# Splitting the destination-value gather so its first chunks run ahead of the edge-row gather, with new thresholds on the shared ring semaphores

A Trainium2 kernel in raw Bass, reviewed for correctness before it was run.

## The reference

~~~python
import numpy as np
import jax
import jax.numpy as jnp
def _softmax(x, axis=-1):
    return jax.nn.softmax(x, axis=axis)
def _gelu(x):
    return jax.nn.gelu(x, approximate=True)
def _silu(x):
    return jax.nn.silu(x)
def _sigmoid(x):
    return jax.nn.sigmoid(x)
def _layernorm(x, axis=-1, eps=1e-05):
    m = jnp.mean(x, axis=axis, keepdims=True)
    v = jnp.var(x, axis=axis, keepdims=True)
    return (x - m) / jnp.sqrt(v + eps)
def _scatter_add(tgt, idx, src, axis=0):
    return tgt.at[idx].add(src)
def _segment_sum(src, seg, n):
    return jax.ops.segment_sum(src, seg, n)
kernel_name = 'mk_gnn_preln_d2_gnn_r64_608392'
def setup_inputs(seed: int=0):
    np.random.seed(seed)
    _w = jnp.asarray
    def _rec_inputs():
        import jax
        import jax.numpy as jnp
        _gk = jax.random.key(seed)
        x = -0.0005121 + 1.001 * jax.random.normal(jax.random.fold_in(_gk, 1), (100000, 64), jnp.float32)
        src = jax.random.randint(jax.random.fold_in(_gk, 2), (25000,), 0, 100000, jnp.int32)
        dst = jnp.minimum((100000 * jax.random.uniform(jax.random.fold_in(_gk, 3), (25000,)) ** 2.0).astype(jnp.int32), 99999)
        _o = jnp.argsort(dst, stable=True)
        src = src[_o]
        dst = dst[_o]
        edge_attr_3 = 0.000438201 + 0.99985 * jax.random.normal(jax.random.fold_in(_gk, 12), (25000, 3), jnp.float32)
        edge_weight = jax.random.uniform(jax.random.fold_in(_gk, 14), (25000,), jnp.float32, 0.0, 0.999999)
        return (x, src, dst, edge_attr_3, edge_weight)
    x, src, dst, edge_attr_3, edge_weight = _rec_inputs()
    def _L0_gnn_setup():
        import jax, jax.numpy as jnp
        import numpy as np
        N_NODES = 50000
        N_EDGES = 500000
        FEAT = 64
        HEADS = 4
        key = jax.random.key(seed)
        ks = jax.random.split(key, 8)
        x = jax.random.normal(ks[0], (N_NODES, FEAT), jnp.float32)
        edge_index = jax.random.randint(ks[1], (2, N_EDGES), 0, N_NODES)
        edge_vec = jax.random.normal(ks[2], (N_EDGES, 3), jnp.float32)
        edge_len = jax.random.uniform(ks[3], (N_EDGES,), jnp.float32)
        w_proj = jax.random.normal(ks[4], (HEADS, FEAT, FEAT), jnp.float32) / np.float32(np.sqrt(FEAT))
        xav = np.float32(np.sqrt(6.0 / (HEADS + FEAT)))
        radial_score = jax.random.uniform(ks[5], (HEADS, FEAT), jnp.float32, -xav, xav)
        tangential_score = jax.random.uniform(ks[6], (HEADS, FEAT), jnp.float32, -xav, xav)
        radial_distance_scale = jnp.array(1.0, jnp.float32)
        w_out = jax.random.normal(ks[7], (FEAT, FEAT), jnp.float32) / np.float32(np.sqrt(FEAT))
        return {'x': x, 'edge_index': edge_index, 'edge_vec': edge_vec, 'edge_len': edge_len, 'w_proj': w_proj, 'radial_score': radial_score, 'tangential_score': tangential_score, 'radial_distance_scale': radial_distance_scale, 'w_out': w_out}
    _L0_gnn_all = _L0_gnn_setup()
    _L0_gnn_in = {k: v for k, v in _L0_gnn_all.items() if k in ('w_proj', 'radial_score', 'tangential_score', 'radial_distance_scale', 'w_out')}
    del _L0_gnn_all
    def _L1_gnn_setup():
        import jax, jax.numpy as jnp
        import numpy as np
        N_NODES = 100000
        N_EDGES = 18750
        HID = 64
        N_LAYERS = 3
        GAMMA = -0.45
        ZETA = 1.05
        key = jax.random.key(seed)
        ks = jax.random.split(key, 8)
        s = 0.05
        return {'features': jax.random.normal(ks[0], (N_NODES, HID), jnp.float32), 'nb_W': jax.random.normal(ks[1], (N_LAYERS, HID, HID), jnp.float32) * s, 'nb_b': jnp.zeros((N_LAYERS, HID), jnp.float32), 'self_W': jax.random.normal(ks[2], (N_LAYERS, HID, HID), jnp.float32) * s, 'self_b': jnp.zeros((N_LAYERS, HID), jnp.float32), 'att1_W': jax.random.normal(ks[3], (N_LAYERS, 2 * HID, HID), jnp.float32) * s, 'att1_b': jnp.zeros((N_LAYERS, HID), jnp.float32), 'att2_W': jax.random.normal(ks[4], (N_LAYERS, HID, 1), jnp.float32) * s, 'att2_b': jnp.zeros((N_LAYERS, 1), jnp.float32), 'row': jax.random.randint(ks[5], (N_EDGES,), 0, N_NODES, jnp.int32), 'col': jax.random.randint(ks[6], (N_EDGES,), 0, N_NODES, jnp.int32)}
    _L1_gnn_all = _L1_gnn_setup()
    _L1_gnn_in = {k: v for k, v in _L1_gnn_all.items() if k in ('nb_W', 'nb_b', 'self_W', 'self_b', 'att1_W', 'att1_b', 'att2_W', 'att2_b')}
    del _L1_gnn_all
    return {'x': x, 'src': src, 'dst': dst, 'edge_attr_3': edge_attr_3, 'edge_weight': edge_weight, 'L0_gnn_w_proj': _L0_gnn_in['w_proj'], 'L0_gnn_radial_score': _L0_gnn_in['radial_score'], 'L0_gnn_tangential_score': _L0_gnn_in['tangential_score'], 'L0_gnn_radial_distance_scale': _L0_gnn_in['radial_distance_scale'], 'L0_gnn_w_out': _L0_gnn_in['w_out'], 'L1_gnn_nb_W': _L1_gnn_in['nb_W'], 'L1_gnn_nb_b': _L1_gnn_in['nb_b'], 'L1_gnn_self_W': _L1_gnn_in['self_W'], 'L1_gnn_self_b': _L1_gnn_in['self_b'], 'L1_gnn_att1_W': _L1_gnn_in['att1_W'], 'L1_gnn_att1_b': _L1_gnn_in['att1_b'], 'L1_gnn_att2_W': _L1_gnn_in['att2_W'], 'L1_gnn_att2_b': _L1_gnn_in['att2_b']}
def reference(x, src, dst, edge_attr_3, edge_weight, L0_gnn_w_proj, L0_gnn_radial_score, L0_gnn_tangential_score, L0_gnn_radial_distance_scale, L0_gnn_w_out, L1_gnn_nb_W, L1_gnn_nb_b, L1_gnn_self_W, L1_gnn_self_b, L1_gnn_att1_W, L1_gnn_att1_b, L1_gnn_att2_W, L1_gnn_att2_b):
    import jax
    import jax.numpy as jnp
    def _L0_gnn_ref(x, edge_index, edge_vec, edge_len, w_proj, radial_score, tangential_score, radial_distance_scale, w_out):
        import jax, jax.numpy as jnp
        import numpy as np
        N_NODES = 50000
        N_EDGES = 500000
        FEAT = 64
        HEADS = 4
        sender, receiver = (edge_index[0], edge_index[1])
        num_nodes = x.shape[0]
        proj = jnp.einsum('nf,hfg->nhg', x, w_proj)
        delta = proj[sender] - proj[receiver]
        radial_logits = jnp.einsum('ehf,hf->eh', delta, radial_score) - radial_distance_scale * edge_len[:, None]
        tangential_logits = jnp.einsum('ehf,hf->eh', delta, tangential_score)
        def seg_softmax_msg(logits):
            m = jax.ops.segment_max(logits, receiver, num_segments=num_nodes)
            e = jnp.exp(logits - m[receiver])
            s = jax.ops.segment_sum(e, receiver, num_segments=num_nodes)
            alpha = e / s[receiver]
            return jax.ops.segment_sum(alpha[:, :, None] * delta, receiver, num_segments=num_nodes)
        out = seg_softmax_msg(radial_logits) + seg_softmax_msg(tangential_logits)
        out = out.mean(axis=1)
        out = jnp.nan_to_num(out)
        return x + out @ w_out
    def _L1_gnn_ref(features, nb_W, nb_b, self_W, self_b, att1_W, att1_b, att2_W, att2_b, row, col):
        import jax, jax.numpy as jnp
        import numpy as np
        N_NODES = 100000
        N_EDGES = 18750
        HID = 64
        N_LAYERS = 3
        GAMMA = -0.45
        ZETA = 1.05
        n = features.shape[0]
        x = features
        out = features
        for l in range(N_LAYERS):
            f1 = jax.nn.relu(x[row] @ nb_W[l] + nb_b[l])
            f2 = jax.nn.relu(x[col] @ self_W[l] + self_b[l])
            h = jax.nn.relu(jnp.concatenate([f1, f2], axis=1) @ att1_W[l] + att1_b[l])
            log_alpha = (h @ att2_W[l] + att2_b[l])[:, 0]
            mask = jnp.clip(jax.nn.sigmoid(log_alpha) * (ZETA - GAMMA) + GAMMA, 0.0, 1.0)
            rowsum = jax.ops.segment_sum(mask, row, num_segments=n) + 1e-06
            d_inv_sqrt = jnp.clip(rowsum ** (-0.5), 0.0, 10.0)
            vals = mask * d_inv_sqrt[row] * d_inv_sqrt[col]
            x = jax.ops.segment_sum(vals[:, None] * x[col], row, num_segments=n)
            out = out + x
        return out
    edge_index = jnp.stack([src, dst])
    h = jnp.maximum(_layernorm(x, axis=-1), 0.0)
    x = x + _L0_gnn_ref(h, edge_index, edge_attr_3, edge_weight, L0_gnn_w_proj, L0_gnn_radial_score, L0_gnn_tangential_score, L0_gnn_radial_distance_scale, L0_gnn_w_out)
    h = jnp.maximum(_layernorm(x, axis=-1), 0.0)
    x = x + _L1_gnn_ref(h, L1_gnn_nb_W, L1_gnn_nb_b, L1_gnn_self_W, L1_gnn_self_b, L1_gnn_att1_W, L1_gnn_att1_b, L1_gnn_att2_W, L1_gnn_att2_b, src, dst)
    return x
_drawn_inputs = setup_inputs
def setup_inputs(seed=0):
    import zlib
    import numpy as np
    out = dict(_drawn_inputs(seed))
    spreads = {'L1_gnn_nb_b': (0.0, 0.8),
     'L1_gnn_self_b': (0.0, 0.8),
     'L1_gnn_att1_b': (0.0, 0.8),
     'L1_gnn_att2_b': (0.0, 0.311)}
    factors = {'edge_weight': 8.0,
     'L0_gnn_radial_score': 3.219,
     'L0_gnn_tangential_score': 3.19,
     'L1_gnn_self_W': 2.755}
    for name, (base, spread) in spreads.items():
        noise = np.random.default_rng([zlib.crc32(name.encode()), seed]).standard_normal(out[name].shape)
        drawn = base * np.exp(spread * noise) if base else spread * noise
        out[name] = jnp.asarray(drawn.astype(out[name].dtype))
    for name, factor in factors.items():
        out[name] = (out[name] * factor).astype(out[name].dtype)
    return out
~~~

## The kernel before

This version passed the check below.

Parts that the change does not touch are left out, as marked.

~~~python
from contextlib import ExitStack
import numpy as np
import concourse.bass as bass
from concourse import mybir
F32 = mybir.dt.float32
BF16 = mybir.dt.bfloat16
I32 = mybir.dt.int32
ALU = mybir.AluOpType
ACT = mybir.ActivationFunctionType
AX = mybir.AxisListType
ds = bass.ds
P = 128
N, F = 100000, 64
E = 25000
HEADS, LAYERS = 4, 3
H8 = 2 * HEADS
GAMMA, ZETA = -0.45, 1.05
LN_EPS = 1e-5
TE = 126
CARRY = TE
T = 200
HT = T // 2
SLOTS = T * TE
C = 4
NCH = T // C
RING = 5
DEEP = 24
ROWF = 2 * F + 1
GRP = 5
NG = T // GRP
EP_ = 125
PAIRS_IN = 2 * 16 * T // RING
ROWS_IN = PAIRS_IN + 16 * T // RING
SORT = 32768
SW = SORT // P
HALF = N // 2
OFFSET = 1 << 23
FLIP = -2147483648 + 32767
NOWHERE = 2.0e6
FAR = 1.0e6
T1 = 196
SL1 = T1 * P
RB1 = SL1 // 256
NC1 = T1 // C
USE_DST, USE_PUT, USE_POS = 0, 1, 2
LOW = -1.0e38
HUGE = 3.4028234663852886e38
HC = 8
KC = T // HC
SCAN = KC * TE
RW = 8
DCH = 96
DB = NCH
DA = DCH - DB
TAILP = (N - P * RW * DCH) // (2 * RW)
assert P * RW * DCH + 2 * RW * TAILP == N
def build(nc, a, out):
    ctx = ExitStack()
    with ctx:
        def sb(name, shape, dt=F32):
            return ctx.enter_context(nc.sbuf_tensor(name, shape, dt))
        def sem(name):
            return ctx.enter_context(nc.semaphore(name))
        def dram(name, shape, dt=F32):
            return nc.dram_tensor(name, shape, dt, kind="Internal").ap()
        def at(ap, offset, pattern):
            return bass.AP(tensor=ap.tensor, offset=offset, ap=pattern)
        key_d = dram("keys", (2, SORT))
        e_d = dram("edge_rows", (E, ROWF))
        dstf_d = dram("dst_float", (E, 1))
        NTROW = 128 + T * 128 + 128
        node_d = dram("tile_nodes", (2, NTROW))
        flag_d = dram("tile_flags", (2, 2, T))
        pos_d = dram("position_of", (N, 1))
        x1_d = dram("x_after_layer0", (N, F))
        xt_d = [dram(f"layer_rows{l}", (SL1, F)) for l in range(2)]
# ... lines 77 to 84 left out
        S = regs[:, :].bitcast(BF16).rearrange("p (t e) -> p t e", e=P)
# ... lines 86 to 91 left out
        KA, KB = b1[:, 0:512], b1[:, 512:1024]
        NI = b1[:, 1024:1536].bitcast(I32)
        NF = b1[:, 1536:2048]
        EI = b1[:, 2048:2560].bitcast(I32)
        T1t, T2t = b1[:, 2560:3072], b1[:, 3072:3584]
        SG = b1[:, 4352:4368]
        PI = b1[:, 4368:4369].bitcast(I32)
        PB = b1[:, 4369:4376].bitcast(I32)
        TR = b1[0:HT, 4400:4400 + 512].bitcast(I32)
# ... lines 101 to 105 left out
        ND = ndf[:, 0:254].rearrange("r (q j) -> r q j", j=127)
# ... lines 107 to 109 left out
        NE = b1[0:HT, 9080:9080 + 252].rearrange("r (q j) -> r q j", j=126)
        NLt = b1[0:HT, 9600:9602]
        FUt = b1[0:HT, 9602:9604]
        NX = ndf[0:RB1, 254:512]
        NXr = b2[0:RB1, 2000:2258]
        EX, EXr = b2[0:RB1, 2300:2556], b2[0:RB1, 2600:2856]
        NP, EP = b2[0:RB1, 2900:3158], b2[0:RB1, 3200:3456]
        SC, SN = b2[0:RB1, 3500:3756], b2[0:RB1, 3800:4056]
        FULL = b2[0:RB1, 4060:4061]
        N48 = b2[0:RB1, 4061:4062]
        SMB = b2[0:RB1, 4100:4228].bitcast(BF16)
        PIX = [b2[0:RB1, 4300 + k * RB1:4300 + (k + 1) * RB1] for k in range(2)]
        PADT = b1[0:1, 9700:9828]
        INIT = b1[0:100, 10000:11000]
        node = [sb("node0", [P, T])]
        scat_i = [sb(f"scat_i{o}", [P, n_], I32) for o, n_ in enumerate((T, T1))]
        own_i = sb("own_i", [P, T1], I32)
        far_i = sb("far_i", [P, T1], I32)
# ... lines 128 to 131 left out
        G = sb("G", [P, 2, C, 2, F])
        XC = sb("XC", [P, 2, C, 2, F])
        SQ = sb("SQ", [P, 2, C, 2, F])
        VS = sb("VS", [P, 2, C, F])
        TS = sb("TS", [P, 2, C, F])
# ... lines 137 to 141 left out
        GR = regs[:, 0:DEEP * 8 * F].rearrange("p (r c d f) -> p r c d f", c=C, d=2, f=F)
        ROW = b2[:, 6000:6000 + 2 * C * ROWF].rearrange("p (b c f) -> p b c f", b=2, f=ROWF)
        DT = [regs[0:F + 1, k * GRP * P:(k + 1) * GRP * P] for k in range(2)]
        SE = sb("SE", [P, T, 2])
        Zs = [t_[:, :, :, :, :].rearrange("p b c d f -> p (b c d f)").rearrange("p (c h f) -> p c h f", c=C, f=F) for t_ in (G, XC)]
        ZTs = [SQ[:, :, :, :, :].rearrange("p b c d f -> p (b c d f)"), den[:, 1024:2048]]
        LGP = regs[:, 9480:9480 + T * H8]
        BT = den[:, 3200:4000].rearrange("p (t h) -> p t h", h=HEADS)
        NB = [den[:, k * 512:(k + 1) * 512].rearrange("p (t e) -> p t e", e=P) for k in range(2)]
        STg = [den[:, 2048 + k * 512:2560 + k * 512].rearrange("p (t e) -> p t e", e=P) for k in range(2)]
        IDS = den[0:64, 0:SCAN + 2]
        SQn = den[0:64, 0:SCAN]
        SAME = regs[0:64, 0:SCAN + 1]
        NEG = regs[0:64, 3160:3160 + SCAN + 1]
        SL = regs[0:64, 6320:6320 + SCAN]
        SP_ = regs[0:64, 9480:9480 + SCAN]
# ... lines 158 to 160 left out
        FLS = den[0:F, 4000:4400].rearrange("f (t k) -> f t k", k=2)
        AF, AB, BF_, BB = [den[0:F, k * 200:(k + 1) * 200] for k in range(4)]
        CF = den[0:F, 1024:1424].rearrange("f (k t) -> f k t", k=2)
        CT = den[0:HT, 1424:1680].rearrange("r (q f) -> r q f", f=F)
        FLB = [sb(f"FLB{o}", [F, 2, T]) for o in range(1)]
# ... lines 166 to 170 left out
        TAB = regs[:, 9500:9884].bitcast(BF16).rearrange("p (k j) -> p k j", k=3)
        four = lambda ap: ap.rearrange("p c d f -> p (c d) f")
        LR = [[regs[:, 6400 + b * 768 + n_ * 256:6656 + b * 768 + n_ * 256].rearrange("p (k f) -> p k f", f=F) for n_ in range(3)] for b in range(2)]
        LR.append([four(G[:, 0, 2:4]), four(G[:, 1, 2:4]), four(XC[:, 0, 2:4])])
# ... lines 175 to 177 left out
        QI = [regs[:, 11880 + k * T1:11880 + (k + 1) * T1].bitcast(I32) for k in range(3)]
        far_r = regs[:, 12468:12468 + T1]
        ER = regs[0:RB1, 12670:12798].bitcast(BF16).rearrange("r (q j) -> r q j", q=2)
        FT = [den[:, b * 256:(b + 1) * 256] for b in range(2)]
        F12 = [den[:, 512 + b * 512:1024 + b * 512] for b in range(2)]
        HH = [den[:, 1536 + b * 256:1792 + b * 256] for b in range(2)]
        RB = [XC[:, b, 0:2].rearrange("p c d f -> p (c d f)").bitcast(BF16) for b in range(2)]
        OH = [SQ[:, b, 0:2].rearrange("p c d f -> p (c d f)").bitcast(BF16) for b in range(2)]
        PICK = [den[:, 1024 + k * 256:1280 + k * 256] for k in range(C)]
        Z = [den[:, 2048 + b * 256:2304 + b * 256].rearrange("p (k f) -> p k f", f=F) for b in range(2)]
        MR, PF, PB_, MT, DEGR = [den[0:RB1, 2560 + k * 256:2816 + k * 256] for k in range(5)]
        B1, B2, CARF, CARB = [den[0:1, 3840 + k * 100:3840 + k * 100 + RB1] for k in range(4)]
        X2 = den[0:1, 4240:4242]
        SUM = [G[:, b, 0:2].rearrange("p c d f -> p (c d) f") for b in range(2)]
        link, linkR, full, A1, A2r = [sb(n_, [1, RB1]) for n_ in ("link", "linkR", "full", "both_full", "both_fullR")]
        CR2 = sb("CR2", [1, 2])
        crossB = sb("crossB", [P, 1])
# ... lines 195 to 204 left out
        SWAP = sb("SWAP", [P, P])
# ... lines 206 to 218 left out
        bank = [ctx.enter_context(nc.psum_tensor(f"bank{i}", [P, 512], F32)) for i in range(8)]
# ... lines 220 to 244 left out
        def flat8(t_, b):
            return t_[:, b].rearrange("p c d f -> p (c d f)")
        def pair_major(t_):
            return t_[:, 0:T1].rearrange("p (c h q) -> p q h c", q=2, h=2)
        def by_pair(t_):
            return t_.rearrange("p (q h) f -> p q h f", h=2)
        def by_half(t_):
            return t_.rearrange("p (h q) f -> p q h f", h=2)
        def early(c):
            return isinstance(c, int) and c < 2
        def tiles(c, shift=0):
            return slice(c * C + shift, c * C + shift + C) if isinstance(c, int) else ds(c * C + shift, C)
        def one(c, k):
            return slice(c * C + k, c * C + k + 1) if isinstance(c, int) else ds(c * C + k, 1)
        def bc(ap, n):
            return ap.unsqueeze(len(ap.shape)).broadcast_to([*ap.shape, n])
        ctx.enter_context(nc.allow_non_contiguous_dma(reason="columns of flags, biases and ends of tiles"))
        block = ctx.enter_context(nc.Block())
        def dense_rows(ap, c):
            if isinstance(c, int):
                return ap[0:P * RW * DCH, :].rearrange("(p c r) f -> c p r f", c=DCH, r=RW)[c]
            return ap[0:P * RW * DCH, :].rearrange("(p c r) f -> c p r f", c=DCH, r=RW)[ds(c, 1)].rearrange("o p r f -> (o p) r f")
        def dense_tail(ap, u):
            return ap[P * RW * DCH:N, :].rearrange("(p u r) f -> u p r f", u=2, r=RW)[u]
        dBuf = list(zip(dX, dC, dQ))
        assert all(len(range(k, DA + 2, 3)) == (DA + 2) // 3 for k in range(3))
        RUN_A, RUN_B = ("da", 0, 0), ("da", DA + 2, (DA + 2) // 3)
        LOOP_A, LOOP_B = ("dl", 0, 0), ("dl", DB, DB // 2)
        def dense_stores(k):
            return len(range(k, DA + 2, 3))
        def dense_first(v, tag, c, k, n, j, buf):
            X_, C_, _ = buf[k]
# ... lines 277 to 284 left out
        def dense_third(v, tag, c, k, n, buf):
            X_, C_, _ = buf[k]
# ... lines 287 to 299 left out
        def dense_sp(sp, tag, src, dst):
            t_ = tag
            def load(c, k, j):
                if j is not None:
                    sp.wait_ge(signal(f"{t_[0]}_out{k}"), (j + t_[2]) * 16)
                if isinstance(c, int) and c >= DA:
                    sp.dma_start(dX[k][0:TAILP], dense_tail(src, c - DA)).then_inc(signal(f"{t_[0]}_in{k}"), 16)
                else:
                    sp.dma_start(dX[k], dense_rows(src, c)).then_inc(signal(f"{t_[0]}_in{k}"), 16)
            def store(c, k):
                sp.wait_ge(signal(f"{t_[0]}_done"), c + (t_[1] + 1))
                if isinstance(c, int) and c >= DA:
                    sp.dma_start(dense_tail(dst, c - DA), dX[k][0:TAILP]).then_inc(signal(f"{t_[0]}_out{k}"), 16)
                else:
                    sp.dma_start(dense_rows(dst, c), dX[k]).then_inc(signal(f"{t_[0]}_out{k}"), 16)
            for c in range(3):
# ... lines 316 to 327 left out
        def dense_dve(v, tag):
            t_, parts = tag, lambda c: P if not isinstance(c, int) or c < DA else TAILP
            dense_first(v, t_, 0, 0, P, 0, dBuf)
            dense_first(v, t_, 1, 1, P, 0, dBuf)
# ... lines 332 to 345 left out
        def dense_act(s_, tag):
            t_, parts = tag, lambda c: P if not isinstance(c, int) or c < DA else TAILP
            dense_square(s_, t_, 0, 0, P, dBuf)
            turns = (DA - 1) // 3
# ... lines 350 to 356 left out
                dense_root(s_, t_, c, c % 3, parts(c), dBuf)
        def pairs_sp(sp):
            for c in range(NCH + 1):
                if c < NCH:
                    b = c % 2
                    if c >= 2:
                        sp.wait_ge(signal(f"dl_out{b}"), 16 * (c // 2))
                    sp.dma_start(dBuf[b][0], dense_rows(a["x"], c + DA)).then_inc(signal(f"dl_in{b}"), 16)
                if c:
                    e, b = c - 1, (c - 1) % 2
                    sp.wait_ge(signal("g_row"), e + 1)
                    sp.dma_start(at(e_d, e * C * ROWF, [[T * ROWF, EP_], [1, C * ROWF]]),
                                 ROW[0:EP_, b].rearrange("p c f -> p (c f)")).then_inc(signal(f"e_out{b}"), 16)
                    sp.wait_ge(signal("dl_done"), e + 1)
                    sp.dma_start(dense_rows(x1_d, e + DA), dBuf[b][0]).then_inc(signal(f"dl_out{b}"), 16)
            for b in range(2):
                sp.wait_ge(signal(f"dl_out{b}"), 16 * (NCH // 2))
        def norm_dve(v, tag, c, b, dtag, buf, rows):
            flat = lambda t_: t_[:, b].rearrange("p c d f -> p (c d) f")
            v.tensor_reduce(stat[:, b, 0], rows, AX.X, ALU.add)
            v.drain()
            v.scalar_tensor_tensor(flat(XC), bc(stat[:, b, 0], F), -1.0 / F, rows, ALU.mult, ALU.add).then_inc(signal(f"{tag}_cen"), 1)
            if c:
                dense_third(v, dtag, c - 1, 1 - b, P, buf)
            v.wait_ge(signal(f"{tag}_sq"), c + 1)
            v.tensor_reduce(stat[:, b, 1], flat(SQ), AX.X, ALU.add).then_inc(signal(f"{tag}_var"), 1)
            dense_first(v, dtag, c, b, P, c // 2, buf)
            v.wait_ge(signal(f"{tag}_std"), c + 1)
            v.reciprocal(stat[:, b, 2], stat[:, b, 2])
            v.drain()
            v.scalar_tensor_tensor(flat(XC), flat(XC), 0.0, bc(stat[:, b, 2], F), ALU.max, ALU.mult)
            v.drain()
        def norm_act(s_, tag, c, b, dtag, buf):
            if c:
                dense_root(s_, dtag, c - 1, 1 - b, P, buf)
            s_.wait_ge(signal(f"{tag}_cen"), c + 1)
            s_.activation(SQ[:, b], XC[:, b], ACT.Square).then_inc(signal(f"{tag}_sq"), 1)
            s_.wait_ge(signal(f"{tag}_var"), c + 1)
            s_.activation(stat[:, b, 2], stat[:, b, 1], ACT.Sqrt, bias=eps_c[:, :], scale=1.0 / F).then_inc(signal(f"{tag}_std"), 1)
            dense_square(s_, dtag, c, b, P, buf)
        def pair_need(c):
            return (32 * C) * (c // RING + 1)
        def rows_need(q):
            return PAIRS_IN + (16 * GRP) * (q // RING + 1)
        def pairs(ap):
            return ap.rearrange("p c f -> p (c f)")
        def build_S_sp(sp, tag, o):
            def step(c, b, j):
                if not early(c):
                    sp.wait_ge(signal(f"{tag}_made{b}"), j)
                off = 128 + c * 512
                src = node_d[o:o + 1, off:off + 512] if isinstance(c, int) else node_d[o:o + 1, ds(off, 512)]
                sp.dma_start(NB[b].rearrange("p t e -> p (t e)"), src.broadcast_to([P, 512])).then_inc(signal(f"{tag}_ids{b}"), 16)
            pipelined(sp, [(0, step)])
        def build_S_dve(v, tag, o):
            def step(c, b, j):
                v.wait_ge(signal(f"{tag}_ids{b}"), (j + 1) * 16)
                v.tensor_tensor(S[:, tiles(c), :], NB[b], bc(node[o][:, tiles(c)], P), ALU.is_equal).then_inc(signal(f"{tag}_made{b}"), 1)
            pipelined(v, [(0, step)])
            v.drain()
            v.tensor_copy(SE[:, :, :], S[:, :, TE:])
            v.drain().then_inc(signal(f"{tag}_S"), 1)
        def carry_dve(v, tag, i=0):
            nl, fu = FLB[0][:, 0, :], FLB[0][:, 1, :]
            m = T - 1
            v.wait_ge(signal(f"{tag}_fl_c"), NCH * (i + 1))
            v.tensor_tensor(AF, nl, fu, ALU.mult)
            v.tensor_tensor(AB[:, 0:m], nl[:, 0:m], fu[:, 1:T], ALU.mult)
            v.tensor_tensor(BF_[:, 0:m], nl[:, 0:m], FLS[:, 0:m, 1], ALU.mult)
            v.tensor_tensor(BB[:, 0:m], nl[:, 0:m], FLS[:, 1:T, 0], ALU.mult)
            v.memset(CF[:, :, :], 0.0)
            v.drain()
            v.tensor_tensor_scan(CF[:, 0, 1:T], AF[:, 0:m], BF_[:, 0:m], 0.0, ALU.mult, ALU.add)
            v.tensor_tensor_scan(CF[:, 1, 0:m][:, ::-1], AB[:, 0:m][:, ::-1], BB[:, 0:m][:, ::-1], 0.0, ALU.mult, ALU.add)
            v.drain().then_inc(signal(f"{tag}_carry"), 1)
            v.wait_ge(signal(f"{tag}_carry_t"), i + 1)
            v.tensor_copy(CT.rearrange("r q f -> r (q f)"), bank[0][0:HT, 0:256]).then_inc(signal(f"{tag}_carry"), 1)
        def carry_pe(pe, tag, i=0):
            pe.wait_ge(signal(f"{tag}_carry"), 2 * i + 1)
            for q in range(4):
                ins = pe.transpose(bank[0][0:HT, q * F:(q + 1) * F], CF[:, q // 2, (q % 2) * HT:(q % 2 + 1) * HT], ident[0:F, 0:F])
            ins.then_inc(signal(f"{tag}_carry_t"), 1)
        def carry_sp(sp, tag, big, i=0):
            sp.wait_ge(signal(f"{tag}_carry"), 2 * i + 2)
            for q in range(4):
                sp.dma_start(big[CARRY + q // 2:CARRY + q // 2 + 1, (q % 2) * HT:(q % 2 + 1) * HT, :], CT[:, q, :]).then_inc(signal(f"{tag}_carried"), 16)
        def L0_sp(sp):
            for h in range(H8):
# ... lines 445 to 448 left out
                sp.dma_start(IDS[rows, SCAN + 1:SCAN + 2], at(node_d, 128 + KC * 128, [[KC * 128, HC], [1, 1]])).then_inc(signal("scan_ids"), 16)
            for n_ in range(2):
                sp.wait_ge(signal("ends_up"), n_ + 1)
                sp.dma_start(crow[0:1, 0:320], ccol[0:64, 0:5]).then_inc(signal("ends_row"), 16)
                sp.wait_ge(signal("carry_row"), n_ + 1)
                sp.dma_start(ccol[0:64, 5:7], carr[0:1, 0:128]).then_inc(signal("carry_col"), 16)
            sp.dma_start(FLB[0][:, :, :], at(flag_d, 0, [[0, F], [1, 2 * T]])).then_inc(signal("flags"), 16)
            sp.wait_ge(signal("alpha_out"), 4)
            build_S_sp(sp, "s0", 0)
            carry_sp(sp, "m", big1)
        def L0_pool(g, top):
            def step(c, b, j):
                g.wait_ge(signal("n_rows"), c + 1)
                g.sem_inc(signal("turn"), 1)
                for k in range(C):
                    g.indirect_dma_start(x1_d, bass.IndirectOffsetOnAxis(ap=idx_s[:, b, k:k + 1], axis=0), G[:, b, k, 0, :], None,
                                         bounds_check=top, oob_is_err=False).then_inc(signal(f"n_out{b}"), 16)
            pipelined(g, [(0, step)])
            for b in range(2):
# ... lines 468 to 475 left out
        def row_carry(v, n_, is_max):
            R = crow[0:1, 0:320].rearrange("o (q k) -> o q k", k=5)
            last, frst, lp, ln_, full = [R[:, :, k] for k in range(5)]
            m = 63
            A_, B_ = carr[0:1, 128:192], carr[0:1, 192:256]
            A2_, B2_ = carr[0:1, 256:320], carr[0:1, 320:384]
            O = carr[0:1, 0:128].rearrange("o (q k) -> o q k", k=2)
            first = LOW if is_max else 0.0
            v.wait_ge(signal("ends_row"), 16 * (n_ + 1))
            v.memset(O, first)
            v.tensor_tensor(A_[:, 0:m], lp[:, 1:64], full[:, 0:m], ALU.mult)
            v.tensor_tensor(A2_[:, 0:m], ln_[:, 0:m], full[:, 1:64], ALU.mult)
            if is_max:
# ... lines 489 to 495 left out
                op0, op1 = ALU.add, ALU.max
            else:
                v.tensor_tensor(B_[:, 0:m], lp[:, 1:64], last[:, 0:m], ALU.mult)
                v.tensor_tensor(B2_[:, 0:m], ln_[:, 0:m], frst[:, 1:64], ALU.mult)
# ... lines 500 to 503 left out
            v.drain().then_inc(signal("carry_row"), 1)
            v.wait_ge(signal("carry_col"), 16 * (n_ + 1))
        def L0_dve(v):
            v.wait_ge(signal("e_in"), 16 * 3)
            for c in range(NCH):
                b = c % 2
                v.wait_ge(signal(f"ring{c % RING}"), pair_need(c))
                rows = GR[:, c % DEEP]
                norm_dve(v, "g", c, b, LOOP_A, dBuf, rows.rearrange("p c d f -> p (c d) f"))
# ... lines 513 to 542 left out
            segment_ends(v, SL, ALU.mult, ALU.add, 0.0, SAME)
            row_carry(v, 1, False)
            v.tensor_tensor_scan(SP_, SAME[:, 0:SCAN], SL, ccol[0:64, 5:6], ALU.mult, ALU.add)
            v.tensor_tensor_scan(SQn[:, ::-1], SAME[:, 1:SCAN + 1][:, ::-1], SL[:, ::-1], ccol[0:64, 6:7], ALU.mult, ALU.add)
# ... lines 547 to 555 left out
            for q in range(4):
                n_ = min(8, KC - 8 * q)
                v.wait_ge(signal("sm_back"), q + 1)
                B = bank[4 + q % 2][0:TE, 0:n_ * 64].rearrange("p (k r h c) -> p k r h c", r=2, h=HEADS, c=HC)
                for k in range(n_):
                    v.tensor_copy(BTv[0:TE, 8 * q + k], B[:, k, 0])
                v.drain()
# ... lines 563 to 591 left out
        def L0_act(s_):
# ... lines 593 to 604 left out
            def logits(q):
                s_.wait_ge(signal("d_lg"), q + 1)
                s_.activation(LGPk[:, q % GRP * GRP:(q % GRP + 1) * GRP, :, q // GRP],
                              bank[4 + q % 2][:, 0:GRP * H8].rearrange("p (k h) -> p k h", h=H8), ACT.Copy).then_inc(signal("lg_ready"), 1)
            LGPk = LGP.rearrange("p (k h c) -> p k h c", k=KC, h=H8)
            staged(NG, [(0, rows_t), (1, logits)])
            SLk = SL.rearrange("q (k e) -> q k e", e=TE)
            for q in range(7):
                n_ = min(4, KC - 4 * q)
                s_.wait_ge(signal("sm_t"), q + 1)
                s_.activation(SLk[:, 4 * q:4 * q + n_, :], bank[q % 2][0:64, 0:n_ * P].rearrange("q (k e) -> q k e", e=P)[:, :, 0:TE], ACT.Copy).then_inc(signal("sm_in"), 1)
            s_.wait_ge(signal("sm_sub"), 1)
            s_.activation(SL, SL, ACT.Exp).then_inc(signal("sm_exp"), 1)
# ... lines 618 to 648 left out
        def L0_pe(pe):
            def turn(q):
                b = q % 2
                pe.wait_ge(signal(f"ring{q % RING}"), rows_need(q))
                if q >= 2:
                    pe.wait_ge(signal("d_ev"), q - 1)
# ... lines 655 to 720 left out
        def order1_tiles_sp(sp):
            sp.wait_ge(signal("decoded1"), 1)
            sp.dma_start(at(same_d, 0, [[256, RB1], [1, 256]]), SMB).then_inc(signal("flags1"), 16)
            sp.dma_start(cross_d, smr[48:49, 256:257]).then_inc(signal("flags1"), 16)
        def ring_need(use, i):
            k = i % RING
            return ROWS_IN + (16 * C) * (use * len(range(k, NC1, RING)) + i // RING + 1)
        def ahead(g, use, order, issue):
            for i, c in enumerate(order):
                landed = signal(f"ring{i % RING}")
                if i >= RING:
                    g.wait_ge(landed, ring_need(use, i - RING))
                for u in range(C * c, C * c + C):
                    issue(u).then_inc(landed, 16)
        def ahead_done(eng, use):
            for k in range(RING):
                eng.wait_ge(signal(f"ring{k}"), ROWS_IN + (16 * C) * ((use + 1) * len(range(k, NC1, RING))))
        FORWARD, REVERSED = list(range(NC1)), list(range(NC1))[::-1]
        def order_of(l):
            return REVERSED if l else FORWARD
        def half_need(b, l, i):
            return 16 * (l * len(range(b, NC1, 2)) + i // 2 + 1)
        def L1_pool(g, top):
            ahead(g, USE_POS, FORWARD, lambda u: g.indirect_dma_start(
                DCc[:, u:u + 1], None, pos_d, bass.IndirectOffsetOnAxis(ap=far_i[:, u:u + 1], axis=0), bounds_check=top, oob_is_err=False))
            ahead_done(g, USE_POS)
            g.sem_inc(signal("pos_in"), 1)
            for c in range(NC1):
# ... lines 749 to 751 left out
                for k in range(C):
                    for d, ix in enumerate((own_i, far_i)):
                        grp, u = d * C + k, tile_of(c, k)
                        g.indirect_dma_start(G[:, b, grp // 2, grp % 2, :], None, x1_d, bass.IndirectOffsetOnAxis(ap=ix[:, u:u + 1], axis=0),
                                             bounds_check=top, oob_is_err=False).then_inc(signal(f"h_in{b}"), 16)
            g.wait_ge(signal("pos_split"), 1)
            for c in range(NC1):
# ... lines 759 to 765 left out
            for c in range(NC1):
                b = c % 2
                g.wait_ge(signal("q2_fin"), c + 1)
                for k in range(C):
                    u = tile_of(c, k)
                    g.indirect_dma_start(out, bass.IndirectOffsetOnAxis(ap=scat_i[1][:, u:u + 1], axis=0), SUM[b][:, k, :], None,
                                         bounds_check=top, oob_is_err=False).then_inc(signal(f"f_out{b}"), 16)
            for b in range(2):
                g.wait_ge(signal(f"f_out{b}"), 16 * C * len(range(b, NC1, 2)))
        def sums_of(ap, c):
            return ap[C * P * c:C * P * (c + 1), :].rearrange("(k e) f -> e k f", e=P)
        def tile_of(c, grp):
            return C * c + 2 * (grp % 2) + grp // 2
        def L1_sp(sp):
# ... lines 780 to 810 left out
            for l in range(LAYERS):
# ... lines 812 to 819 left out
                def load(c):
# ... lines 821 to 824 left out
                    for n_ in range(2):
                        sp.dma_start(LR[b][1 + n_], sums_of(xt_d[n_], c)).then_inc(signal(f"q2_ld{b}"), 16)
                if l < 2:
                    staged(NC1, [(0, spread), (5, store)])
                    for b in range(2):
                        sp.wait_ge(signal(f"q_stored{b}"), 16 * len(range(b, NC1, 2)) * (l + 1))
                    sp.sem_inc(signal("table"), 1)
                else:
                    for b in range(2):
                        sp.wait_ge(signal(f"h_stored{b}"), 16 * len(range(b, NC1, 2)))
                    staged(NC1, [(0, spread), (2, load)])
        def L1_dve(v):
# ... lines 837 to 883 left out
            for l in range(LAYERS):
                rowsum_dve(v, l)
                aggregate_dve(v, l)
                if l < 2:
                    v.wait_ge(signal("s_bt"), NC1 * (l + 1))
                    for c in REVERSED:
                        lo, hi = 2 * P * c, 2 * P * (c + 1)
                        v.drain()
                        v.tensor_tensor_scan(ownT[:, lo:hi][:, ::-1], sameB[:, lo + 1:hi + 1][:, ::-1], ownT[:, lo:hi][:, ::-1],
                                             ownT[:, hi:hi + 1] if c < NC1 - 1 else 0.0, ALU.mult, ALU.max).then_inc(signal("h_own"), 1)
        def rowsum_dve(v, l):
            v.wait_ge(signal("r_sig"), l + 1)
# ... lines 896 to 948 left out
        def aggregate_dve(v, l):
# ... lines 950 to 967 left out
            def scan(c):
# ... lines 969 to 971 left out
                v.wait_ge(signal("z_t"), l * NC1 + c + 1)
                v.tensor_tensor_scan(ownT[:, lo:hi], sameB[:, lo:hi], bank[c % 2][:, 0:256], ownT[:, lo - 1:lo] if c else 0.0, ALU.mult, ALU.add).then_inc(signal("s_scan"), 1)
                if c == NC1 - 1:
                    v.drain().then_inc(signal("s_last"), 1)
# ... lines 976 to 1032 left out
        def L1_pe(pe):
# ... lines 1034 to 1038 left out
            for l in range(LAYERS):
                order = order_of(l)
                def turn(i, l=l, order=order):
# ... lines 1042 to 1048 left out
                    else:
                        pe.wait_ge(signal(f"ring{i % RING}"), ring_need(USE_POS + l, i))
                        for q in range(2):
                            ins = pe.transpose(bank[b][:, (2 + q) * P:(3 + q) * P], far[:, C * c + 2 * q:C * c + 2 * q + 2, :].rearrange("p h f -> p (h f)"), ident[:, :])
# ... lines 1053 to 1062 left out
                def m2(i, l=l):
# ... lines 1064 to 1067 left out
                    pe.matmul(bank[4 + b][:, 0:256], at1[:, 0, l, :], F12[b][:, 0:256], start=True, stop=False)
                    pe.matmul(bank[4 + b][:, 0:256], at1[:, 1, l, :], F12[b][:, 256:512], start=False, stop=True).then_inc(signal("h_m2"), 1)
                def m3(i, l=l, order=order):
                    c = order[i]
# ... lines 1072 to 1120 left out
        def _(sp):
# ... lines 1122 to 1143 left out
            sp.wait_ge(signal("floats_made"), 1)
            sp.dma_start(dstf_d[0:full * SW, :].rearrange("(p j) w -> p (j w)", j=SW), NF[0:full, 0:SW]).then_inc(signal("tables_out"), 16)
            sp.dma_start(dstf_d[full * SW:E, :].rearrange("(p j) w -> p (j w)", p=1), NF[full:full + 1, 0:part]).then_inc(signal("tables_out"), 16)
            sp.dma_start(pos_d.rearrange("(p j) w -> p (j w)", p=100), INIT).then_inc(signal("tables_out"), 16)
            sp.wait_ge(signal("sorted"), 1)
# ... lines 1149 to 1168 left out
        def _(v):
# ... lines 1170 to 1302 left out
            v.tensor_copy(scat_i[0][:, 0:T], bank[1][:, 0:T])
            v.tensor_copy(perm_i[0][:, 0:T], bank[2][:, 0:T])
            v.wait_ge(signal("tiles_turned"), 2)
            halves = lambda b_: b_[:, 0:T1].rearrange("p (q h c) -> p q h c", q=2, h=2)
            v.tensor_scalar(pair_major(own_i), halves(bank[5]), float(N - 1), None, ALU.min)
            v.tensor_copy(pair_major(scat_i[1]), halves(bank[3]))
            v.tensor_copy(pair_major(perm_i[1]), halves(bank[4]))
            flags = [bank[5][0:1, 200 + k * RB1:200 + (k + 1) * RB1] for k in range(3)]
            v.tensor_copy(link[:, :], flags[0])
# ... lines 1312 to 1341 left out
        def _(pe):
# ... lines 1343 to 1363 left out
            for o_, t_, r_ in ((bank[3][0:RB1, 0:258], NX, NXr), (bank[4][0:RB1, 0:256], EX, EXr)):
                pe.matmul(o_, PIX[0], t_, start=True, stop=False)
                ins = pe.matmul(o_, PIX[1], r_, start=False, stop=True)
            ins.then_inc(signal("laid1"), 1)
            pe.wait_ge(signal("decoded"), 1)
            for n_, t_ in enumerate((NTt, SIt, Et)):
                for h in range(2):
                    ins = pe.transpose(bank[n_][:, h * HT:(h + 1) * HT], t_[:, h, :], ident[0:HT, 0:HT])
            ins.then_inc(signal("tiles_turned"), 1)
            pe.wait_ge(signal("decoded1"), 1)
            for n_, t_ in enumerate((SC, EP, NP[:, 1:257])):
                for q in range(2):
                    pe.transpose(bank[3 + n_][:, q * RB1:(q + 1) * RB1], t_[:, q * P:(q + 1) * P], ident[0:RB1, 0:RB1])
            for n_, t_ in enumerate((smr[:, 0:1], FULL, smr[:, 256:257])):
                ins = pe.matmul(bank[5][0:1, 200 + n_ * RB1:200 + (n_ + 1) * RB1], t_, ident[0:RB1, 0:RB1], start=True, stop=True)
            ins.then_inc(signal("tiles_turned"), 1)
            L0_pe(pe)
            L1_pe(pe)
        @block.gpsimd
        def _(g):
            top = g.to_reg(N - 1)
            for o in range(2):
                g.iota(EI[:, o * SW:(o + 1) * SW], [[1, SW]], base=0, channel_multiplier=SW)
            g.iota(PI, [[0, 1]], base=0, channel_multiplier=1)
            g.iota(posn, [[P, T1]], base=0, channel_multiplier=1)
            g.iota(stepn, [[1, 256]], base=0, channel_multiplier=0)
            g.memset(ident[:, :], 0.0)
            g.memset(SWAP[:, :], 0.0)
            for k in range(2):
                g.memset(PIX[k], 0.0)
            g.drain()
            g.tensor_copy(posv, posn)
            g.tensor_copy(steps[:, :], stepn)
            g.affine_select(ident[:, :], ident[:, :], [[-1, P]], ALU.not_equal, 1.0, base=0, channel_multiplier=1)
            g.affine_select(SWAP[:, 0:F], SWAP[:, 0:F], [[-1, F]], ALU.not_equal, 1.0, base=-F, channel_multiplier=1)
            g.affine_select(SWAP[:, F:P], SWAP[:, F:P], [[-1, F]], ALU.not_equal, 1.0, base=0, channel_multiplier=1)
            g.affine_select(PIX[0][:, 0:49], PIX[0][:, 0:49], [[-1, 49]], ALU.not_equal, 1.0, base=0, channel_multiplier=1)
            g.affine_select(PIX[1], PIX[1], [[1, RB1]], ALU.not_equal, 1.0, base=-146, channel_multiplier=1)
            g.drain().then_inc(signal("iotas"), 1)
            g.wait_ge(signal("e_in"), 16 * 3)
            for c in range(NCH):
                landed = signal(f"ring{c % RING}")
                if c >= RING:
                    g.wait_ge(landed, pair_need(c - RING))
                if c >= DEEP:
                    g.wait_ge(signal("g_row"), c - DEEP + 1)
                for k in range(C):
                    for d in range(2):
                        g.indirect_dma_start(GR[:, c % DEEP, k, d, :], None, a["x"],
                                             bass.IndirectOffsetOnAxis(ap=by_e[d][:, c * C + k:c * C + k + 1], axis=0),
                                             bounds_check=top, oob_is_err=False).then_inc(landed, 16)
            g.wait_ge(signal("indices_ready"), 1)
            g.wait_ge(signal("tables_out"), 16 * 3)
            g.wait_ge(signal("nodes_out"), 16 * 5)
            g.wait_ge(signal("flags1"), 32)
            for b in range(2):
                g.wait_ge(signal(f"e_out{b}"), 16 * (NCH // 2))
            for q in range(NG):
                landed = signal(f"ring{q % RING}")
                if q >= RING:
                    g.wait_ge(landed, rows_need(q - RING))
                for t in range(q * GRP, (q + 1) * GRP):
                    g.indirect_dma_start(big[:, t, :], None, e_d, bass.IndirectOffsetOnAxis(ap=perm0[:, t:t + 1], axis=0),
                                         bounds_check=top, oob_is_err=False).then_inc(landed, 16)
            for k in range(RING):
                g.wait_ge(signal(f"ring{k}"), ROWS_IN)
            ahead(g, USE_DST, FORWARD, lambda u: g.indirect_dma_start(
                farf[:, u:u + 1], None, dstf_d, bass.IndirectOffsetOnAxis(ap=perm_i[1][:, u:u + 1], axis=0), bounds_check=top, oob_is_err=False))
            ahead(g, USE_PUT, FORWARD, lambda u: g.indirect_dma_start(
                pos_d, bass.IndirectOffsetOnAxis(ap=scat_i[1][:, u:u + 1], axis=0), posv[:, u:u + 1], None, bounds_check=top, oob_is_err=False))
            ahead_done(g, USE_PUT)
            g.tensor_copy(far_i[:, :], farf[:, :])
            g.drain()
            L0_pool(g, top)
            L1_pool(g, top)
mid_side, end_side = [], []
_INS = ["x", "src", "dst", "edge_weight", "L0_gnn_w_proj", "L0_gnn_radial_score", "L0_gnn_tangential_score",
        "L0_gnn_radial_distance_scale", "L0_gnn_w_out", "L1_gnn_nb_W", "L1_gnn_nb_b", "L1_gnn_self_W",
        "L1_gnn_self_b", "L1_gnn_att1_W", "L1_gnn_att1_b", "L1_gnn_att2_W", "L1_gnn_att2_b"]
def kernel(**inputs):
    import concourse.bacc as bacc
    from concourse.bass_utils import run_bass_kernel_spmd
    nc = bacc.Bacc("TRN2", target_bir_lowering=False, num_devices=1)
    arrays, a = {}, {}
    for name in _INS:
        value = np.ascontiguousarray(inputs[name])
        if value.ndim == 0:
            value = value.reshape(1)
        arrays["in_" + name] = value
        a[name] = nc.dram_tensor("in_" + name, value.shape, mybir.dt.from_np(value.dtype), kind="ExternalInput").ap()
    out = nc.dram_tensor("out_0", (N, F), F32, kind="ExternalOutput").ap()
    del mid_side[:], end_side[:]
    build(nc, a, out)
    r = run_bass_kernel_spmd(nc, [arrays], core_ids=[0])
    return r.results[0]["out_0"]
~~~

## The change

The Pool queue idles between the last pair gather and the moment all edge rows are stored in `e_d`. The change moves the first `FIRST = 10` of 49 chunks of the destination gather (`dstf_d` into `farf`) into that gap, since they need only the sorted indices and the float table. The remaining 39 chunks stay after the row gather. The five ring semaphores are still shared by all phases, so `first_in` and a shifted `rows_need` account for the increments that now come earlier.

~~~diff
--- before.py
+++ after.py
@@ -30,8 +30,9 @@
 NG = T // GRP
 EP_ = 125
 PAIRS_IN = 2 * 16 * T // RING
 ROWS_IN = PAIRS_IN + 16 * T // RING
+FIRST = 10
 SORT = 32768
 SW = SORT // P
 HALF = N // 2
 OFFSET = 1 << 23
@@ -395,10 +396,12 @@
             s_.activation(stat[:, b, 2], stat[:, b, 1], ACT.Sqrt, bias=eps_c[:, :], scale=1.0 / F).then_inc(signal(f"{tag}_std"), 1)
             dense_square(s_, dtag, c, b, P, buf)
         def pair_need(c):
             return (32 * C) * (c // RING + 1)
+        def first_in(k, n_=FIRST):
+            return PAIRS_IN + (16 * C) * len(range(k, n_, RING))
         def rows_need(q):
-            return PAIRS_IN + (16 * GRP) * (q // RING + 1)
+            return first_in(q % RING) + (16 * GRP) * (q // RING + 1)
         def pairs(ap):
             return ap.rearrange("p c f -> p (c f)")
         def build_S_sp(sp, tag, o):
             def step(c, b, j):
@@ -1413,8 +1416,19 @@
                                              bass.IndirectOffsetOnAxis(ap=by_e[d][:, c * C + k:c * C + k + 1], axis=0),
                                              bounds_check=top, oob_is_err=False).then_inc(landed, 16)
             g.wait_ge(signal("indices_ready"), 1)
             g.wait_ge(signal("tables_out"), 16 * 3)
+            def fetch_dst(c0, c1):
+                for c in range(c0, c1):
+                    landed = signal(f"ring{c % RING}")
+                    if c - c0 >= RING:
+                        g.wait_ge(landed, first_in(c % RING, c - RING + 1) if c0 == 0 else ring_need(USE_DST, c - RING))
+                    for u in range(C * c, C * c + C):
+                        g.indirect_dma_start(farf[:, u:u + 1], None, dstf_d, bass.IndirectOffsetOnAxis(ap=perm_i[1][:, u:u + 1], axis=0),
+                                             bounds_check=top, oob_is_err=False).then_inc(landed, 16)
+            fetch_dst(0, FIRST)
+            for k in range(RING):
+                g.wait_ge(signal(f"ring{k}"), first_in(k))
             g.wait_ge(signal("nodes_out"), 16 * 5)
             g.wait_ge(signal("flags1"), 32)
             for b in range(2):
                 g.wait_ge(signal(f"e_out{b}"), 16 * (NCH // 2))
@@ -1426,10 +1440,9 @@
                     g.indirect_dma_start(big[:, t, :], None, e_d, bass.IndirectOffsetOnAxis(ap=perm0[:, t:t + 1], axis=0),
                                          bounds_check=top, oob_is_err=False).then_inc(landed, 16)
             for k in range(RING):
                 g.wait_ge(signal(f"ring{k}"), ROWS_IN)
-            ahead(g, USE_DST, FORWARD, lambda u: g.indirect_dma_start(
-                farf[:, u:u + 1], None, dstf_d, bass.IndirectOffsetOnAxis(ap=perm_i[1][:, u:u + 1], axis=0), bounds_check=top, oob_is_err=False))
+            fetch_dst(FIRST, NC1)
             ahead(g, USE_PUT, FORWARD, lambda u: g.indirect_dma_start(
                 pos_d, bass.IndirectOffsetOnAxis(ap=scat_i[1][:, u:u + 1], axis=0), posv[:, u:u + 1], None, bounds_check=top, oob_is_err=False))
             ahead_done(g, USE_PUT)
             g.tensor_copy(far_i[:, :], farf[:, :])
~~~

## The check

The check is the build for the chip, then a run in the instruction-level simulator with its race detector on. The run must end, and the outputs must be finite and agree with the reference within bounds. The ways it can end:

A. it passes
B. a data race: two accesses to the same memory (SBUF, PSUM or DRAM) that nothing orders, a PSUM bank conflict among them
C. a semaphore race: a wait that different increments can meet, or an increment or clear that is not ordered with a wait and can change what the wait sees
D. deadlock or hang: instructions wait on each other for ever, whether the build finds the cycle, the simulator stops, or the run times out
E. NaN or inf turns up in an output or on the way
F. wrong values: finite, but they differ from the reference by more than the check allows
G. a read of memory that was never written or still holds another tile's data, or an access out of bounds
H. the build refuses the kernel: no space, an operand or instruction that the hardware rules do not allow, or a check of the builder such as low-precision accumulation
I. the chip stops the program with an error

## The review, before the run

**Ring totals.** Pairs give each ring 10 chunks × 8 DMAs × 16 = 1280 (`PAIRS_IN`). The early destination chunks add 2 × 4 × 16 = 128, so `first_in(k)` = 1408 on all five rings. Rows add 8 groups × 5 × 16 = 640, ending at 2048. `ring_need(USE_DST, 10)` = 1920 + 64·3 = 2112, which is 2048 plus one chunk. Final counts agree, so later `USE_PUT`, `USE_POS` and `ahead_done` thresholds stay reachable. No hang is seen from the arithmetic.

**Handover from pairs to early chunks (least trust).** On the ring semaphores, the pair loop waits only for `pair_need(c - RING)`. When it ends, chunks 45..49 may be in flight, one per ring, each owing 128 increments. Pool then waits for `indices_ready` and `tables_out`. Both appear to be produced before DVE enters the pair loop, and neither waits for those five chunks.

`fetch_dst(0, FIRST)` waits only under `if c - c0 >= RING`, so chunks 0..4 go out at once on the same semaphores. On ring0 the value can be 1152 with 128 owed by pair chunk 45 and 64 by destination chunk 0. DVE waits for `pair_need(45)` = 1280 before reading `GR[:, 45 % DEEP]`. That wait can be met by all 128 pair increments, or by 64 of them plus the 64 from `farf`.

The Trainium skill's "DMA: Bandwidth & Descriptors" says completion is not FIFO and that two DMAs in flight on one semaphore can satisfy a wait early. Sharing the Pool queue therefore does not order their increments of that semaphore. DVE can still be far behind here: issuing pair chunk 49 needs only `g_row` ≥ 26.

The old code closed this gap. The first user of the rings after pairs was the row gather, behind both `e_out` waits. Those need every `g_row`, hence every pair landing. The new fetch sits above them.

**Handover from rows to the remaining chunks.** The loop `g.wait_ge(signal(f"ring{k}"), ROWS_IN)` still waits for 1920, but rows now end at 2048. Issuing group 35 already required `rows_need(30)` = 1968, so 1920 is met trivially.

Chunks 10..14 then go out while groups 35..39 may be in flight: 80 owed by rows and 64 by destinations on each ring. PE's `rows_need(35)` = 2048 can be met by 64 destination increments plus 16 row increments, with four row gathers into `big` not landed. This is the same ambiguity a second time, on all five rings.

**Checked and sound.**
- Early chunks to rows: Pool waits for `first_in(k)` = 1408 on each ring before group 0, and that is everything issued.
- Inside `fetch_dst(0, 10)`: chunk 5 waits for 1344 on ring0, which includes pair chunk 45 and destination chunk 0. This is exact, but it comes after chunk 0 was issued.
- Inside `fetch_dst(10, 49)`: chunk 15 waits for 2112, the full issued total.
- `USE_DST` to `USE_PUT` overlaps on a ring as before, but the next wait asks for the whole total.
- `dstf_d` is complete at `tables_out` ≥ 48.
- `perm_i[1]` appears to be ready at `indices_ready`; the signalling line is not shown.
- Every column of `farf` is written once: chunks 0..9, then 10..48. `ahead_done(g, USE_PUT)` covers them before the copy to `far_i`.
- Bounds, dtypes and shapes of the gathers are unchanged. There is no new PSUM use or arithmetic.

**Open.** The allocation of `farf` is not shown. If it aliased a pair-phase buffer, the earlier write would be a data race.

**Outcome.** In a simulated run the older gathers probably land first, so values could well be right. A detector that demands one determined set of increments per wait should object, first at DVE's wait for pair chunks 45..49. If it instead drops the unproved ordering, the DVE read of `GR` is reported as a data race.

A 0.11, B 0.14, C 0.69, D 0.02, E 0.01, F 0.01, G 0.01, H 0.01, I 0.00

Forecast: C.

## The result

The version failed with a semaphore race.

~~~text
SemaphoreRace: DVE (I-3411) waits for semaphore $172 ring0 >= 1280, which can be met by Pool (I-18619) (incremented it to 1168), Pool (I-18620) (incremented it to 1184), Pool (I-18621) (incremented it to 1200), Pool (I-18622) (incremented it to 1216), Pool (I-18623) (incremented it to 1232), Pool (I-18624) (incremented it to 1248), Pool (I-18625) (incremented it to 1264), Pool (I-18626) (incremented it to 1280) and also by Pool (I-18619) (incremented it to 1168), Pool (I-18620) (incremented it to 1184), Pool (I-18621) (incremented it to 1200), Pool (I-18622) (incremented it to 1216), Pool (I-18623) (incremented it to 1232), Pool (I-18624) (incremented it to 1248), Pool (I-18625) (incremented it to 1264), Pool (I-18626) (incremented it to 1280), Pool (I-18669) (incremented it to 1296), Pool (I-18670) (incremented it to 1312), Pool (I-18671) (incremented it to 1328), Pool (I-18672) (incremented it to 1344), Pool (I-18693) (incremented it to 1408): on hardware the wait may pass after either.
~~~

## The repair

A later version passed the same check. Against the failing version:

~~~diff
--- before.py
+++ after.py
@@ -1419,34 +1419,36 @@
             g.wait_ge(signal("tables_out"), 16 * 3)
             def fetch_dst(c0, c1):
                 for c in range(c0, c1):
                     landed = signal(f"ring{c % RING}")
                     if c - c0 >= RING:
                         g.wait_ge(landed, first_in(c % RING, c - RING + 1) if c0 == 0 else ring_need(USE_DST, c - RING))
                     for u in range(C * c, C * c + C):
                         g.indirect_dma_start(farf[:, u:u + 1], None, dstf_d, bass.IndirectOffsetOnAxis(ap=perm_i[1][:, u:u + 1], axis=0),
                                              bounds_check=top, oob_is_err=False).then_inc(landed, 16)
+            for k in range(RING):
+                g.wait_ge(signal(f"ring{k}"), PAIRS_IN)
             fetch_dst(0, FIRST)
             for k in range(RING):
                 g.wait_ge(signal(f"ring{k}"), first_in(k))
             g.wait_ge(signal("nodes_out"), 16 * 5)
             g.wait_ge(signal("flags1"), 32)
             for b in range(2):
                 g.wait_ge(signal(f"e_out{b}"), 16 * (NCH // 2))
             for q in range(NG):
                 landed = signal(f"ring{q % RING}")
                 if q >= RING:
                     g.wait_ge(landed, rows_need(q - RING))
                 for t in range(q * GRP, (q + 1) * GRP):
                     g.indirect_dma_start(big[:, t, :], None, e_d, bass.IndirectOffsetOnAxis(ap=perm0[:, t:t + 1], axis=0),
                                          bounds_check=top, oob_is_err=False).then_inc(landed, 16)
             for k in range(RING):
-                g.wait_ge(signal(f"ring{k}"), ROWS_IN)
+                g.wait_ge(signal(f"ring{k}"), first_in(k) + 16 * T // RING)
             fetch_dst(FIRST, NC1)
             ahead(g, USE_PUT, FORWARD, lambda u: g.indirect_dma_start(
                 pos_d, bass.IndirectOffsetOnAxis(ap=scat_i[1][:, u:u + 1], axis=0), posv[:, u:u + 1], None, bounds_check=top, oob_is_err=False))
             ahead_done(g, USE_PUT)
             g.tensor_copy(far_i[:, :], farf[:, :])
             g.drain()
             L0_pool(g, top)
             L1_pool(g, top)
 mid_side, end_side = [], []
~~~

## Which parts matter

Each of these was run through the same check:

- only the part of the repair at lines 1428 to 1428 (from `fetch_dst(0, FIRST)`) of the failing version: failed with a semaphore race ("SemaphoreRace: PE (I-12129) waits for semaphore $172 ring0 >= 2048, which can be met by Pool (I-18934) (incremented it to 1984), Pool (I-18935) (incremented it to 2000), Pool (I-18936) (incremented it to 2016), Pool (I-18937) (incremented it to 2032), Pool (I-18938) (incremented it to 2048) and also by Pool (I-18934) (incremented it to 1984), Pool (I-18935) (incremented it to 2000), Pool (I-18936) (incremented it to 2016), Pool (I-18937) (incremented it to 2032), Pool (I-18938) (incremented it to 2048), Pool (I-18968) (incremented it to 2064), Pool (I-18")
- only the part of the repair at lines 1443 to 1443 (from `g.wait_ge(signal(f"ring{k}"), ROWS_IN)`) of the failing version: failed with a semaphore race, as before

## Why

**The fault.** Five ring semaphores are shared by successive gather phases. The change lets a new phase start on a ring while DMAs of the old phase may still be in flight and another engine still has an old threshold to wait for. This happens at two handovers.

**Pairs to early destination chunks.** Pair chunk 45 uses ring0. Each pair chunk adds 4 × 2 × 16 = 128, so ring0 stands at 9 × 128 = 1152 before it and 1280 after it. `pair_need(45)` is 128 × 10 = 1280, the threshold in the message, waited for in `L0_dve` by `v.wait_ge(signal(f"ring{c % RING}"), pair_need(c))`.

In the failing version Pool leaves the pair loop with chunk 45 possibly owing its 128. It waits for `indices_ready` and `tables_out`, neither of which is shown to follow that landing. Then `fetch_dst(0, FIRST)` starts. Its only ring wait is under `if c - c0 >= RING`, so destination chunk 0 goes to ring0 without one.

The message shows exactly this. The eight increments 1168 to 1280 are pair chunk 45. The four from 1296 to 1344 are destination chunk 0. The one to 1408 is by value the last of destination chunk 5 (1344 + 64). The message does not list 1360 to 1392 and does not say why.

In the earlier version the first user of the rings after the pairs was the row gather. It stood behind the `e_out` waits, which need every `g_row` and so every pair landing. The new call sits above those waits.

**Rows to the remaining destination chunks.** `rows_need` was shifted by 128, so the rows on a ring end at 1408 + 640 = 2048. The Pool wait before the second `fetch_dst` still asks for `ROWS_IN` = 1920. Issuing group 35 already required `rows_need(30)` = 1968, so that wait orders nothing. Destination chunk 10 can then be issued on ring0 while group 35 owes 80, and PE waits for `rows_need(35)` = 2048.

**The repair.** Two parts, and the part runs show that each is needed.

- The `PAIRS_IN` waits before `fetch_dst(0, FIRST)` hold all early chunks until each ring has its full 1280. Alone, they moved the failure to PE's wait for ring0 >= 2048. The second set printed for it, which is cut off, runs from 1984 to 2048, the five row DMAs of group 35, and then has 2064, the first increment of destination chunk 10.
- Replacing `ROWS_IN` with `first_in(k) + 16 * T // RING` makes the second handover wait for 2048. Alone, it left the first failure as it was.

With both, at these two handovers no later increment is issued on a ring until everything issued on it before has landed. DVE's 1280 then means all pair DMAs on that ring, and PE's 2048 means all row DMAs. This cures the ambiguity and does not merely silence it. The early fetch still precedes the `nodes_out`, `flags1` and `e_out` waits.

The definitions of `first_in` and `rows_need`, the waits inside `fetch_dst`, the `first_in(k)` loop after the early chunks, and the gather itself are unchanged in the passing version and are not at fault.

**Not settled.** The messages name only ring0. By the same arithmetic rings 1 to 4 have the same gap for pair chunks 46 to 49 and groups 36 to 39, but no printed run reports them. What the added waits cost in time is not shown.

## On a chip

Probably yes: the Trainium skill's "DMA: Bandwidth & Descriptors" reports that two DMAs in flight on one semaphore can let a wait pass before the first has fully landed, with stale data read on trn2. By the code, DVE could then read slot 45 % 24 = 21 of `GR` while it still holds rows of pair chunk 21, and PE could use rows of `big` that have not landed. No run on a chip is shown, so how often it would happen is unknown.

## The review in hindsight

The forecast was right, for the right place. The deciding step was to take the end of the pair loop and ask what is still owed on each ring: "On ring0 the value can be 1152 with 128 owed by pair chunk 45 and 64 by destination chunk 0." Comparing this with `pair_need(45)` = 1280 gave the tool's threshold and its first twelve increments.

Asking what had closed the gap before was equally useful. The `e_out` waits had stood between pairs and the next ring user, and the new call was placed above them.

The second handover was also found, by noting that 1968 had already been awaited when 1920 was asked for. The run with only the first part of the repair reports the PE wait for 2048 that the review named there.

One difference of detail: the review described a mixed set, 64 from pairs and 64 from `farf`. The tool's second set holds all eight pair increments plus later ones. Both rest on the same missing order.

## What to carry to other kernels

When a phase is moved earlier on a semaphore that several phases share, write down what each ring still owes at the moment the moved phase issues its first DMA, and look for another engine that still waits for an old threshold. Check which wait used to stand between the phases; it may have given the order only by its place in the code. When thresholds shift, recompute every constant wait as well: one at or below a value that the same engine has already awaited on that semaphore, while it only counts up, orders nothing. At each handover, check whether the issuing engine waits for the full total issued so far on that semaphore.
